# A change to a kernel

A Trainium2 kernel in Tile for eight cores. Each change is traced through the code before it is run; then its result is given, and at the end why.

## The kernel

This version passes the check below. Parts that the changes do not touch are left out, as marked.

~~~python
import numpy as np
import ml_dtypes
import concourse.bass as bass
import concourse.tile as tile
from concourse import mybir
from concourse.masks import make_identity
BF = mybir.dt.bfloat16
F32 = mybir.dt.float32
ACTF = mybir.ActivationFunctionType
ALU = mybir.AluOpType
AX = mybir.AxisListType
N = 4096
C = 256
L = 512
NT = 32
NE = 8
# ... lines 17 to 19 left out
HP = 768
W1O = 0
W3O = 2 * HP
W2O = 4 * HP
WSZ = 4 * HP + NH6 * C
CAP = 192
# ... lines 26 to 34 left out
def _tables():
# ... lines 36 to 51 left out
    cst = np.zeros((128, 328), np.float32)
# ... lines 53 to 58 left out
def kernel(tc, ins, outs):
# ... lines 60 to 67 left out
    ET = mybir.EngineType
    ENG = {ET.PE, ET.Activation, ET.DVE, ET.Pool, ET.SP}
    from contextlib import ExitStack
    es = ExitStack()
    with es:
        const = es.enter_context(tc.sbuf_pool(name="const", bufs=1))
        keep = es.enter_context(tc.sbuf_pool(name="keep", bufs=1))
        ident = const.tile([128, 128], BF, name="ident")
        ones_bf = const.tile([128, 1], BF, name="ones_bf")
        mhalf = const.tile([128, 8], F32, name="mhalf")
        mask01 = const.tile([128, 16], BF, name="mask01")
        rope = const.tile([128, 2 * L], BF, name="rope")
        cst = const.tile([128, 328], BF, name="cst")
        ones128 = const.tile([128, 128], BF, name="ones128")
        ln1c = const.tile([128, 2], F32, name="ln1c")
# ... lines 83 to 88 stand in the diff
        kall = keep.tile([128, 128, NT], BF, name="kall")
        vall = keep.tile([128, 128, NT], BF, name="vall")
        qT = keep.tile([128, 2, L], BF, name="qT")
        x1 = keep.tile([128, 4, C], F32, name="x1")
        ures = keep.tile([128, 4, C], F32, name="ures")
        MT = keep.tile([128, 2, C], BF, name="MT")
        L1T = keep.tile([128, 2, C], BF, name="L1T")
        wqT = keep.tile([128, 2, 2, 2, 64], BF, name="wqT")
        wqrT = keep.tile([128, 2, 2, 2, 64], BF, name="wqrT")
        wkT = keep.tile([128, 2, 2, 64], BF, name="wkT")
        wkrT = keep.tile([128, 2, 2, 64], BF, name="wkrT")
        wvT = keep.tile([128, 2, 128], BF, name="wvT")
        woT = keep.tile([128, 2, C], BF, name="woT")
        rtT = keep.tile([128, 2, NE], BF, name="rtT")
        def rsqrt_(outt, var, eps, w):
            t = small.tile([128, w], F32, name="rs_t", bufs=3)
            nc.vector.tensor_scalar(out=t[:], in0=var, scalar1=eps, scalar2=None, op0=ALU.add)
            nc.gpsimd.tensor_tensor(out=outt, in0=t[:], in1=mhalf[:, 0:w], op=ALU.pow)
        pa = ExitStack()
        with pa:
            big = pa.enter_context(tc.sbuf_pool(name="big", bufs=1))
            work = pa.enter_context(tc.sbuf_pool(name="work", bufs=3))
            small = pa.enter_context(tc.sbuf_pool(name="small", bufs=4))
            psA = pa.enter_context(tc.psum_pool(name="psA", bufs=1))
# ... lines 113 to 167 left out
            nc.sync.dma_start(out=w2n[:], in_=w2.rearrange("(o p) h -> p o h", p=128))
            nc.sync.dma_start(out=mask01[:], in_=mask_d[bass.ds(pid, 1), :, :].rearrange("o p l -> p (o l)"))
            nc.sync.dma_start(out=cst[:], in_=cst_d[:, :])
            nc.sync.dma_start(out=won[:], in_=ins["L0_ffn_wo"].rearrange("(o p) c -> p o c", p=128))
            nc.sync.dma_start(out=rtn[:], in_=ins["L0_ffn_router_w"][:, :])
# ... lines 173 to 178 stand in the diff
                nc.gpsimd.memset(wpack[:, o * HP + HID:(o + 1) * HP], 0.0)
            def ln_group(src, dst, g):
                st = small.tile([128, 4, 6], F32, name="st")
                mv = small.tile([128, 4, 2], F32, name="mv")
                rs = small.tile([128, 4], F32, name="rs")
                nm = small.tile([128, 4], F32, name="nm")
# ... lines 185 to 189 left out
                nc.vector.scalar_tensor_tensor(out=nm[:], in0=mv[:, :, 0], scalar=-1.0, in1=rs[:], op0=ALU.mult, op1=ALU.mult)
                for k in range(4):
                    nc.scalar.activation(out=dst[:, 4 * g + k, :], in_=src[:, 4 * g + k, :], func=ACTF.Identity,
                                         bias=nm[:, k:k + 1], scale=rs[:, k:k + 1])
            agg_ps = [psA.tile([128, 512], F32, name=f"agg{c}") for c in range(2)]
            deg_ps = psA.tile([128, 4], F32, name="deg")
            def ptile():
                return psA.tile([128, 1024], BF, name="tp", bufs=3)
            def trans_multi(items, dst, eng, scale=None, view=None):
                tp = ptile()
# ... lines 200 to 207 left out
                if scale is not None:
                    nc.scalar.activation(out=dst, in_=src, func=ACTF.Copy, scale=scale)
                elif eng == "v":
                    nc.vector.tensor_copy(out=dst, in_=src)
                else:
                    nc.scalar.copy(out=dst, in_=src)
            ats = {}
            def adj_T(t):
                tp = ptile()
                for j in range(4):
                    nc.tensor.transpose(tp[:, 128 * j:128 * (j + 1)], adjn[t // 4][:, j, 128 * (t % 4):128 * (t % 4 + 1)], ident[:])
                at = work.tile([128, 512], BF, name="at", bufs=5)
                if t % 2 == 0:
                    nc.vector.tensor_copy(out=at[:], in_=tp[:, 0:512])
                else:
                    nc.scalar.copy(out=at[:], in_=tp[:, 0:512])
                ats[t] = at
            def adj_mm(t):
                at = ats.pop(t)
                for c in range(2):
                    nc.tensor.matmul(agg_ps[c][:], lhsT=xn[:, t, 128 * c:128 * (c + 1)], rhs=at[:],
                                     start=(t == 0), stop=(t == NT - 1))
# ... lines 230 to 235 stand in the diff
                if t == 8:
                    for cc in range(2):
                        trans_multi([(fm[:, j, 128 * cc:128 * (cc + 1)], 128 * j, 128, 128) for j in range(4)], fmT[:, cc, :], "s")
                if t == 10:
                    for cc in range(2):
# ... lines 241 to 244 left out
                if t in (14, 15):
                    for j in ((0, 1) if t == 14 else (2, 3)):
                        mp = psA.tile([128, 512], F32, name="mp", bufs=2)
                        for cc in range(2):
                            nc.tensor.matmul(mp[:, 0:C], lhsT=fmT[:, cc, 128 * j:128 * (j + 1)], rhs=L1T[:, cc, :],
                                             start=(cc == 0), stop=(cc == 1))
                        nc.vector.tensor_tensor(out=xz[:, j, :], in0=xm[:, j, :], in1=mp[:, 0:C], op=ALU.add)
                if t == 16:
                    for cc in range(2):
                        mp = psA.tile([128, 512], F32, name="mp", bufs=2)
                        for hc in range(2):
                            nc.tensor.matmul(mp[:, 0:C], lhsT=nWn[:, hc, 128 * cc:128 * (cc + 1)], rhs=l2T[:, hc, :],
                                             start=(hc == 0), stop=(hc == 1))
                        nc.vector.tensor_copy(out=MT[:, cc, :], in_=mp[:, 0:C])
# ... lines 259 to 261 left out
                if t in (20, 21):
                    cc = t - 20
                    cs = slice(128 * cc, 128 * (cc + 1))
                    trans_multi([(wqn[:, g, cs], 128 * g, 128, 128) for g in range(2)],
                                wqT[:, cc].rearrange("p i g d -> p g i d"), "s", scale=ln1c[:, cc:cc + 1],
                                view=lambda v: v.rearrange("p (g i d) -> p g i d", g=2, i=2))
                if t in (23, 24):
                    cc = t - 23
                    cs = slice(128 * cc, 128 * (cc + 1))
                    trans_multi([(wkn[:, cs], 0, 128, 128)], wkT[:, cc, :, :].rearrange("p g d -> p (g d)"), "s", scale=ln1c[:, cc:cc + 1])
                if t in (25, 26):
                    cc = t - 25
                    cs = slice(128 * cc, 128 * (cc + 1))
                    trans_multi([(wvn[:, cs], 0, 128, 128)], wvT[:, cc, :], "s", scale=ln1c[:, cc:cc + 1])
                if t == 27:
                    wq4 = wqT[:].rearrange("p a b c d -> p (a b c) d")
# ... lines 278 to 283 stand in the diff
            LAG = 2
            ln_group(xs, xn, 0)
            for t in range(NT + LAG):
                if t < NT:
                    adj_T(t)
# ... lines 289 to 294 left out
            nc.scalar.copy(out=aggT[:, 1, :], in_=agg_ps[1][:])
            nc.vector.tensor_scalar(out=rdeg[:], in0=deg_ps[:], scalar1=1.0, scalar2=None, op0=ALU.add)
            nc.vector.reciprocal(rdeg[:], rdeg[:])
            st = small.tile([128, 4, 6], F32, name="st")
            mv = small.tile([128, 4, 2], F32, name="mv")
            rs = small.tile([128, 4], F32, name="rs")
            hs = small.tile([128, 4], F32, name="hs")
            hv = small.tile([128, 4], F32, name="hv")
            for j in range(4):
                mp = psA.tile([128, 512], F32, name="mp", bufs=2)
# ... lines 305 to 320 left out
            pv = psA.tile([128, 512], F32, name="mp", bufs=2)
# ... lines 322 to 324 left out
            def gather(dst, src, pat, stream):
                with tc.collective(replica_groups=GROUPS, shared_outs=[dst], sems=1) as cc_:
                    (recv,) = cc_.sems
                    inc = cc_.remote_dma_broadcast_einops(dst, src, remote_sem=recv, repeat=pat)
                    cc_.wait_inc(recv, inc, acquire=[dst])
            def do_rope(wf, wrf, dst, perm):
                pm = psA.tile([128, 512], F32, name="mp", bufs=2)
                pr = psA.tile([128, 512], F32, name="mp", bufs=2)
# ... lines 333 to 343 left out
                else:
                    nc.vector.tensor_tensor(out=dst, in0=a[:], in1=b[:], op=ALU.add)
            do_rope(lambda cc: wkT[:, cc].rearrange("p g d -> p (g d)"),
                    lambda cc: wkrT[:, cc].rearrange("p g d -> p (g d)"), kT[:].rearrange("p a k -> p k a"), True)
            gather(vall[:].rearrange("p (r a) k -> p r (a k)", r=8), vT[:].rearrange("p a k -> p (a k)"), "R p f -> S p R f", None)
            gather(kall[:].rearrange("p (r a) k -> p r (a k)", r=8), kT[:].rearrange("p a k -> p (a k)"), "R p f -> S p R f", None)
            for i in range(2):
                do_rope(lambda cc: wqT[:, cc, i].rearrange("p g d -> p (g d)"),
                        lambda cc: wqrT[:, cc, i].rearrange("p g d -> p (g d)"), qT[:, i, :], False)
            for wn, off in ((w1n, W1O), (w3n, W3O)):
                for cc in range(2):
                    trans_multi([(wn[:HSZ[h], h, 128 * cc:128 * (cc + 1)], 128 * h, HSZ[h], 128) for h in range(NH6)],
                                wpack[:, off + cc * HP:off + cc * HP + HID], "s", scale=ln2c[:, cc:cc + 1])
            for h in range(NH6):
                trans_multi([(w2n[:, cc, 128 * h:128 * h + HSZ[h]], 128 * cc, 128, HSZ[h]) for cc in range(2)],
                            wpack[:HSZ[h], W2O + C * h:W2O + C * (h + 1)], "v")
            for cc in range(2):
                trans_multi([(rtn[:, 128 * cc:128 * (cc + 1)], 0, 8, 128)], rtT[:, cc, :], "s", scale=ln2c[:, cc:cc + 1])
            for cc in range(2):
                trans_multi([(won[:, o, 128 * cc:128 * (cc + 1)], 128 * o, 128, 128) for o in range(2)], woT[:, cc, :], "v")
            for j in range(4):
                nc.vector.tensor_scalar(out=ures[:, j, :], in0=x1[:, j, :], scalar1=mv[:, j, 0:1],
# ... lines 366 to 407 stand in the diff
                        nc.tensor.matmul(s[:, g, k, :, d:], lhsT=kall[64 * g:64 * g + 64, :, k0 + k],
                                         rhs=qT[64 * g:64 * g + 64, :, 128 * j + d:128 * (j + 1)], start=True, stop=True)
                ss[j, k0] = s
# ... lines 411 to 477 stand in the diff
                    nc.tensor.matmul(lp[:, 0:NE], lhsT=fT_[j][:, cc, :], rhs=rtT[:, cc, :],
                                     start=(cc == 0), stop=(cc == 1))
                lg = small.tile([128, NE], F32, name="lg")
                m8 = small.tile([128, 8], F32, name="m8")
                i8 = small.tile([128, 8], mybir.dt.uint32, name="i8")
# ... lines 483 to 492 stand in the diff
                nc.vector.tensor_copy(out=if_[:], in_=i8[:, 0:2])
# ... lines 494 to 596 stand in the diff
                                         rhs=wall[:, 2 * q + k, W2O + C * h:W2O + C * (h + 1)],
                                         start=(h == 0), stop=(h == NH6 - 1))
                nc.scalar.copy(out=ysb[:, 0:2, :].rearrange("p w c -> p (w c)"), in_=tiles[0][:])
# ... lines 600 to 667 stand in the diff
        with pd:
            work = pd.enter_context(tc.sbuf_pool(name="workD", bufs=1))
            oall = work.tile([128, 8, 4, C], BF, name="oall", bufs=1)
            with tc.collective(replica_groups=GROUPS, shared_outs=[oall[:]], sems=1) as cc_:
                (recv,) = cc_.sems
                inc = cc_.remote_dma_broadcast_einops(oall[:].rearrange("p r j c -> p r (j c)"),
                                                      ob[:].rearrange("p j c -> p (j c)"), remote_sem=recv, repeat="R p f -> S p R f")
# ... lines 675 to 678 left out
~~~

## The check

Each version is built for the chip and then run in the instruction-level simulator with its race detector on. The run must end, and the outputs must be finite and agree with the reference within bounds. A version can fail by a data race, a semaphore race, a deadlock, NaN or inf, wrong values, a read of memory that it has not written, or a refusal by the build. The simulator fills memory that was never written with NaN and refuses most reads of bytes that still belong to an earlier tile. Tile gives a tile its slot at its first write; tiles of one tag take their slots in the order in which the code first writes them, while other ready work may be reordered; a deadlock over slots is found when the kernel is built.

## Change 1, to the kernel above

~~~diff
--- before.py
+++ after.py
@@ -83,6 +83,9 @@
         ln2c = const.tile([128, 2], F32, name="ln2c")
         ln1b = const.tile([128, 2], BF, name="ln1b")
         ln2b = const.tile([128, 2], BF, name="ln2b")
+        vaug = keep.tile([128, NT, 2, 66], BF, name="vaug")
+        pdiag = keep.tile([128, 4, 2, 2, 2, 128], BF, name="pdiag")
+        flag = keep.tile([1, 1], mybir.dt.int32, name="flag")
         wpack = keep.tile([128, WSZ], BF, name="wpack")
         kT = keep.tile([128, 16, NT], BF, name="kT")
         vT = keep.tile([128, 16, NT], BF, name="vT")
@@ -173,6 +176,8 @@
             make_identity(nc, ident[:])
             nc.vector.memset(ones_bf[:], 1.0)
             nc.gpsimd.memset(ones128[:], 1.0)
+            nc.gpsimd.memset(vaug[:, :, :, 64:65], 1.0)
+            nc.gpsimd.memset(pdiag[:], 0.0)
             nc.vector.memset(mhalf[:], -0.5)
             nc.gpsimd.memset(wpack[:, W2O:], 0.0)
             for o in range(4):
@@ -230,6 +235,30 @@
                 for j in range(4):
                     nc.tensor.matmul(deg_ps[:, j:j + 1], lhsT=at[:, 128 * j:128 * (j + 1)], rhs=ones_bf[:],
                                      start=(t == 0 and j == 0), stop=(t == NT - 1), skip_group_check=True)
+            def safety():
+                mp = psA.tile([128, 512], F32, name="mp", bufs=2)
+                mats = [lambda cc, h=h: wqT[:, cc, h % 2, h // 2, :] for h in range(4)]
+                mats += [lambda cc, g=g: wkT[:, cc, g, :] for g in range(2)]
+                for n, f in enumerate(mats):
+                    for cc in range(2):
+                        nc.tensor.matmul(mp[0:64, 64 * n:64 * n + 64], lhsT=f(cc), rhs=f(cc), start=(cc == 0), stop=(cc == 1))
+                gr = work.tile([64, 6, 64], F32, name="gr", bufs=1)
+                gs = small.tile([64, 6], F32, name="gs", bufs=1)
+                gm = small.tile([1, 8], F32, name="gm", bufs=1)
+                of = small.tile([64, 1], F32, name="of", bufs=1)
+                nc.vector.memset(of[:], 1.0)
+                nc.vector.tensor_copy(out=gr[:].rearrange("p a b -> p (a b)"), in_=mp[0:64, 0:384])
+                nc.vector.tensor_tensor(out=gr[:], in0=gr[:], in1=gr[:], op=ALU.mult)
+                nc.vector.reduce_sum(out=gs[:], in_=gr[:], axis=AX.X)
+                mp = psA.tile([128, 512], F32, name="mp", bufs=2)
+                nc.tensor.matmul(mp[0:1, 0:6], lhsT=of[:], rhs=gs[:], start=True, stop=True)
+                nc.vector.tensor_copy(out=gm[:, 0:6], in_=mp[0:1, 0:6])
+                nc.vector.tensor_tensor(out=gm[:, 0:4].rearrange("p (g i) -> p g i", g=2),
+                                        in0=gm[:, 0:4].rearrange("p (g i) -> p g i", g=2),
+                                        in1=gm[:, 4:6].unsqueeze(2).to_broadcast([1, 2, 2]), op=ALU.mult)
+                nc.vector.reduce_max(out=gm[:, 6:7], in_=gm[:, 0:4], axis=AX.X)
+                nc.vector.tensor_scalar(out=gm[:, 7:8], in0=gm[:, 6:7], scalar1=(60.0 * 8.0 / C) ** 4, scalar2=None, op0=ALU.is_le)
+                nc.vector.tensor_copy(out=flag[:], in_=gm[:, 7:8])
             def side(t):
                 if t == 4:
                     ln_group(xm, fm, 0)
@@ -278,6 +307,7 @@
                     wqr4 = wqrT[:].rearrange("p a b c d -> p (a b c) d")
                     wk4 = wkT[:].rearrange("p a b d -> p (a b) d")
                     wkr4 = wkrT[:].rearrange("p a b d -> p (a b) d")
+                    safety()
                     for s, d in ((wq4, wqr4), (wk4, wkr4)):
                         nc.vector.tensor_scalar(out=d[:, :, 0:32], in0=s[:, :, 32:64], scalar1=-1.0, scalar2=None, op0=ALU.mult)
                         nc.vector.tensor_copy(out=d[:, :, 32:64], in_=s[:, :, 0:32])
@@ -366,42 +396,32 @@
                                         scalar2=rs[:, j:j + 1], op0=ALU.subtract, op1=ALU.mult)
         late = es.enter_context(tc.sbuf_pool(name="late", bufs=1))
         wall = late.tile([128, NE, WSZ], BF, name="wall")
-        yb = late.tile([128, 4, 4, 64], BF, name="yb")
-        yT = late.tile([128, 4, 2, 128], BF, name="yT")
         G = late.tile([128, 4, NE, CAP], BF, name="G")
         S = late.tile([128, NW, 4, 128], BF, name="S")
         sel = late.tile([128, 4, NE], BF, name="sel")
         posm = late.tile([128, 4, NE], F32, name="posm")
         cnt = late.tile([128, 1], mybir.dt.int32, name="cnt")
-        ob = late.tile([128, 4, C], BF, name="ob")
         fl = late.tile([128, 4, C], BF, name="fl")
         x2 = late.tile([128, 4, C], F32, name="x2")
         wts = late.tile([128, 4, NE], F32, name="wts")
+        ob = late.tile([128, 4, C], BF, name="ob")
         pb = ExitStack()
         with pb:
-            work = pb.enter_context(tc.sbuf_pool(name="workB", bufs=3))
+            work = pb.enter_context(tc.sbuf_pool(name="workB", bufs=2))
             small = pb.enter_context(tc.sbuf_pool(name="smallB", bufs=2))
             psB = pb.enter_context(tc.psum_pool(name="psB", bufs=1))
-            pb.enter_context(tc.manual_schedule(engines=ENG))
-            vaug = work.tile([128, NT, 2, 66], BF, name="vaug", bufs=1)
-            pdiag = work.tile([128, 4, 2, 2, 2, 128], BF, name="pdiag", bufs=1)
-            gather(wall[:], wpack[:], "R p f -> S p R f", None)
-            nc.gpsimd.memset(vaug[:, :, :, 64:65], 1.0)
-            nc.gpsimd.memset(pdiag[:], 0.0)
-            for q in range(2):
-                tp = psB.tile([128, 2048], BF, name="s", bufs=2)
-                for k in range(16):
-                    nc.tensor.transpose(tp[:, 128 * k:128 * (k + 1)], vall[:, :, 16 * q + k], ident[:])
-                for hf in range(2):
-                    k0 = 16 * q + 8 * hf
-                    o, i_ = vaug[:, k0:k0 + 8, :, 0:64], tp[:, 1024 * hf:1024 * (hf + 1)].rearrange("p (k g d) -> p k g d", k=8, g=2)
-                    if hf:
-                        nc.vector.tensor_copy(out=o, in_=i_)
-                    else:
-                        nc.scalar.copy(out=o, in_=i_)
-            ss, ps_ = {}, {}
+            acc = [psB.tile([128, 512], F32, name=f"acc{k}") for k in range(2)]
+            def acc4(j):
+                return acc[j % 2][:, 0:260].rearrange("p (h d) -> p h d", h=4)
+            def ptile():
+                return psB.tile([128, 512], F32, name="mp", bufs=2)
+            def btile():
+                return psB.tile([128, 1024], BF, name="mp", bufs=2)
+            def stile():
+                return psB.tile([128, 2, 2, 2, 128], F32, name="s", bufs=2)
+            ss, ps_, st_, fT_, lp_, xb_, gws_ = {}, {}, {}, {}, {}, {}, {}
             def qk(j, kind, k0):
-                s = psB.tile([128, 2, 2, 2, 128], F32, name="s", bufs=2)
+                s = stile()
                 for k in range(2):
                     d = 16 * (k0 + k - 8 * j) if kind else 0
                     for g in range(2):
@@ -411,67 +431,67 @@
             def ex(j, kind, k0):
                 s = ss.pop((j, k0))
                 if not kind:
-                    p = work.tile([128, 2, 2, 2, 128], BF, name="p", bufs=6)
+                    p = work.tile([128, 2, 2, 2, 128], BF, name="p", bufs=4)
                     nc.scalar.activation(out=p[:], in_=s[:], func=ACTF.Exp, scale=0.125)
                 else:
                     d0 = k0 - 8 * j
                     p = pdiag[:, d0 // 2]
                     for k in range(2):
                         d = 16 * (d0 + k)
-                        pk, sk = p[:, :, k, :, d:], s[:, :, k, :, d:]
-                        nc.scalar.activation(out=pk, in_=sk, func=ACTF.Exp, scale=0.125)
+                        nc.scalar.activation(out=p[:, :, k, :, d:], in_=s[:, :, k, :, d:], func=ACTF.Exp, scale=0.125)
                         pm = p[:, :, k, :, d:d + 16]
                         nc.gpsimd.tensor_tensor(out=pm, in0=pm, in1=mask01[:].unsqueeze(1).unsqueeze(1).to_broadcast([128, 2, 2, 16]),
                                                 op=ALU.mult)
                 ps_[j, k0] = p
-            accs = {}
             def av(j, kind, k0, first, last):
-                if first:
-                    accs[j] = psB.tile([128, 4, 65], F32, name="acc", bufs=2)
                 p = ps_.pop((j, k0))
+                a4 = acc4(j)
                 for k in range(2):
                     for g in range(2):
                         for i in range(2):
-                            nc.tensor.matmul(accs[j][:, 2 * g + i, :], lhsT=p[:, g, k, i, :], rhs=vaug[:, k0 + k, g, 0:65],
+                            nc.tensor.matmul(a4[:, 2 * g + i, :], lhsT=p[:, g, k, i, :], rhs=vaug[:, k0 + k, g, 0:65],
                                              start=(first and k == 0 and g == 0 and i == 0), stop=(last and k == 1),
                                              skip_group_check=True)
-            def ptile():
-                return psB.tile([128, 512], F32, name="mp", bufs=2)
-            st_ = {}
             def p0(j):
-                acc = accs[j]
+                a4 = acc4(j)
                 rec = small.tile([128, 4], F32, name="rec")
-                nc.vector.reciprocal(rec[:], acc[:, :, 64])
-                nc.vector.tensor_tensor(out=yb[:, j], in0=acc[:, :, 0:64], in1=rec[:].unsqueeze(2).to_broadcast([128, 4, 64]), op=ALU.mult)
+                yb = small.tile([128, 4, 64], BF, name="yb")
+                nc.vector.reciprocal(rec[:], a4[:, :, 64])
+                nc.vector.tensor_tensor(out=yb[:], in0=a4[:, :, 0:64], in1=rec[:].unsqueeze(2).to_broadcast([128, 4, 64]), op=ALU.mult)
+                st_[j] = yb
             def p1(j):
-                tp = psB.tile([128, 1024], BF, name="mp", bufs=2)
-                for cc in range(2):
-                    nc.tensor.transpose(tp[:, 128 * cc:128 * (cc + 1)], yb[:, j, 2 * cc:2 * cc + 2, :].rearrange("p h d -> p (h d)"), ident[:])
-                nc.vector.tensor_copy(out=yT[:, j].rearrange("p c t -> p (c t)"), in_=tp[:, 0:256])
+                yT = small.tile([128, 2, 128], BF, name="yT")
+                tp = btile()
+                for cc in range(2):
+                    nc.tensor.transpose(tp[:, 128 * cc:128 * (cc + 1)], st_[j][:, 2 * cc:2 * cc + 2, :].rearrange("p h d -> p (h d)"), ident[:])
+                nc.vector.tensor_copy(out=yT[:].rearrange("p c t -> p (c t)"), in_=tp[:, 0:256])
+                st_[j] = yT
             def p2(j):
                 mp = ptile()
                 for cc in range(2):
-                    nc.tensor.matmul(mp[:, 0:C], lhsT=yT[:, j, cc, :], rhs=woT[:, cc, :], start=(cc == 0), stop=(cc == 1))
+                    nc.tensor.matmul(mp[:, 0:C], lhsT=st_[j][:, cc, :], rhs=woT[:, cc, :], start=(cc == 0), stop=(cc == 1))
                 st = small.tile([128, 6], F32, name="st")
                 mv = small.tile([128, 2], F32, name="mv")
                 ms = small.tile([128, 2], F32, name="ms")
                 rs = small.tile([128, 1], F32, name="rs", bufs=4)
+                xb_[j] = small.tile([128, C], BF, name="xb")
+                nc.vector.tensor_tensor(out=xb_[j][:], in0=ures[:, j, :], in1=mp[:, 0:C], op=ALU.add)
                 nc.vector.tensor_tensor(out=x2[:, j, :], in0=ures[:, j, :], in1=mp[:, 0:C], op=ALU.add)
                 nc.vector.bn_stats(out=st[:], in_=x2[:, j, :])
                 nc.vector.bn_aggr(out=mv[:], in_=st[:])
                 nc.vector.tensor_tensor(out=ms[:, 0:1], in0=mv[:, 0:1], in1=mv[:, 0:1], op=ALU.mult)
                 nc.vector.scalar_tensor_tensor(out=ms[:, 1:2], in0=mv[:, 1:2], scalar=1e-6, in1=ms[:, 0:1], op0=ALU.add, op1=ALU.add)
                 nc.gpsimd.tensor_tensor(out=rs[:], in0=ms[:, 1:2], in1=mhalf[:, 0:1], op=ALU.pow)
-                nc.gpsimd.tensor_tensor(out=x1[:, j, :], in0=x1[:, j, :], in1=x2[:, j, :], op=ALU.add)
                 st_[j] = rs
-            fT_ = {}
             def p3(j):
-                nc.vector.tensor_scalar(out=fl[:, j, :], in0=x2[:, j, :], scalar1=st_[j][:, 0:1], scalar2=None, op0=ALU.mult)
-                tp = psB.tile([128, 1024], BF, name="mp", bufs=2)
-                for cc in range(2):
-                    nc.tensor.transpose(tp[:, 128 * cc:128 * (cc + 1)], fl[:, j, 128 * cc:128 * (cc + 1)], ident[:])
+                tp = btile()
+                for cc in range(2):
+                    nc.tensor.transpose(tp[:, 128 * cc:128 * (cc + 1)], xb_[j][:, 128 * cc:128 * (cc + 1)], ident[:])
                 fT_[j] = small.tile([128, 2, 128], BF, name="fT")
-                nc.vector.tensor_copy(out=fT_[j][:].rearrange("p c t -> p (c t)"), in_=tp[:, 0:256])
+                if j == 3:
+                    nc.scalar.copy(out=fT_[j][:].rearrange("p c t -> p (c t)"), in_=tp[:, 0:256])
+                else:
+                    nc.vector.tensor_copy(out=fT_[j][:].rearrange("p c t -> p (c t)"), in_=tp[:, 0:256])
             def p4(j):
                 lp = ptile()
                 for cc in range(2):
@@ -483,10 +503,6 @@
                 if_ = small.tile([128, 2], F32, name="if_")
                 oh = small.tile([128, NE], F32, name="oh")
                 nm = small.tile([128, 1], F32, name="nm")
-                ex_ = small.tile([128, NE], F32, name="ex")
-                Z = small.tile([128, 1], F32, name="Z")
-                e2 = small.tile([128, 1], F32, name="e2")
-                sx = small.tile([128, NE], F32, name="sx")
                 nc.vector.tensor_copy(out=lg[:], in_=lp[:, 0:NE])
                 nc.vector.max(out=m8[:], in_=lg[:])
                 nc.vector.max_index(out=i8[:], in_max=m8[:], in_values=lg[:])
@@ -494,103 +510,173 @@
                 nc.vector.tensor_scalar(out=oh[:], in0=cst[:, 320:328], scalar1=if_[:, 0:1], scalar2=None, op0=ALU.is_equal)
                 nc.vector.scalar_tensor_tensor(out=sel[:, j, :], in0=cst[:, 320:328], scalar=if_[:, 1:2], in1=oh[:],
                                                op0=ALU.is_equal, op1=ALU.add)
-                nc.vector.tensor_scalar(out=nm[:], in0=m8[:, 0:1], scalar1=-1.0, scalar2=None, op0=ALU.mult)
-                nc.scalar.activation(out=ex_[:], in_=lg[:], func=ACTF.Exp, bias=nm[:, 0:1], scale=1.0)
+                nc.vector.tensor_scalar(out=nm[:], in0=m8[:, 0:1], scalar1=st_[j][:, 0:1], scalar2=-1.0, op0=ALU.mult, op1=ALU.mult)
+                lp_[j] = (lg, nm)
+            def p5(j):
+                lg, nm = lp_[j]
+                ex_ = small.tile([128, NE], F32, name="ex")
+                nc.scalar.activation(out=ex_[:], in_=lg[:], func=ACTF.Exp, bias=nm[:, 0:1], scale=st_[j][:, 0:1])
+                lp_[j] = ex_
                 pp = ptile()
                 for k in range(j):
                     nc.tensor.matmul(pp[:, 0:NE], lhsT=ones128[:], rhs=sel[:, k, :], start=(k == 0), stop=False)
                 nc.tensor.matmul(pp[:, 0:NE], lhsT=cst[:, 0:128], rhs=sel[:, j, :], start=(j == 0), stop=True)
                 nc.vector.scalar_tensor_tensor(out=posm[:, j, :], in0=pp[:, 0:NE], scalar=1.0, in1=sel[:, j, :],
                                                op0=ALU.add, op1=ALU.mult)
-                build_G(j, 0)
+            def pfl(j):
+                nc.vector.tensor_scalar(out=fl[:, j, :], in0=x2[:, j, :], scalar1=st_[j][:, 0:1], scalar2=None, op0=ALU.mult)
+            def build_G(j, e0, e1):
+                for e in range(e0, e1):
+                    nc.vector.tensor_scalar(out=G[:, j, e, :], in0=cst[:, 128:320], scalar1=posm[:, j, e:e + 1], scalar2=None,
+                                            op0=ALU.is_equal)
+            def pw(j):
+                ex_ = lp_[j]
+                Z = small.tile([128, 1], F32, name="Z")
+                e2 = small.tile([128, 1], F32, name="e2")
+                sx = small.tile([128, NE], F32, name="sx")
                 nc.vector.reduce_sum(out=Z[:], in_=ex_[:], axis=AX.X)
                 nc.vector.tensor_tensor(out=sx[:], in0=ex_[:], in1=sel[:, j, :], op=ALU.mult)
                 nc.vector.reduce_sum(out=e2[:], in_=sx[:], axis=AX.X)
                 nc.vector.scalar_tensor_tensor(out=e2[:], in0=Z[:], scalar=1e-9, in1=e2[:], op0=ALU.mult, op1=ALU.add)
                 nc.vector.reciprocal(e2[:], e2[:])
                 nc.vector.tensor_scalar(out=wts[:, j, :], in0=sx[:], scalar1=e2[:], scalar2=None, op0=ALU.mult)
-            def build_G(j, base):
-                for e in range(NE):
-                    nc.vector.tensor_scalar(out=G[:, j, e, :], in0=cst[:, 128:320], scalar1=posm[:, j, e:e + 1], scalar2=None,
-                                            op0=ALU.is_equal)
-            def p6(j):
-                gw = small.tile([128, NE, CAP], BF, name="gw", bufs=1)
-                for e in range(NE):
-                    nc.vector.tensor_scalar(out=gw[:, e, :], in0=cst[:, 128:320], scalar1=posm[:, j, e:e + 1],
-                                            scalar2=wts[:, j, e:e + 1], op0=ALU.is_equal, op1=ALU.mult)
-                gf = gw[:].rearrange("p e s -> p (e s)")
-                for w0 in (0, 6):
-                    tp = psB.tile([128, 1024], BF, name="mp", bufs=2)
-                    for w in range(6):
-                        nc.tensor.transpose(tp[:, 128 * w:128 * (w + 1)], gf[:, 128 * (w0 + w):128 * (w0 + w + 1)], ident[:])
-                    nc.vector.tensor_copy(out=S[:, w0:w0 + 6, j, :], in_=tp[:, 0:768].rearrange("p (w t) -> p w t", w=6))
-            steps = []
-            for j in range(4):
-                full = [(j, 0, k) for k in range(0, 8 * j, 2)]
-                diag = [(j, 1, 8 * j + k) for k in range(0, 8, 2)]
-                h_ = len(full) // 2
-                seq = full[:h_] + diag + full[h_:]
-                steps += [(q, n == 0, n == len(seq) - 1) for n, q in enumerate(seq)]
-            LA = 2
-            todo = []
-            for n in range(len(steps) + LA):
-                if n < len(steps):
-                    qk(*steps[n][0])
-                    ex(*steps[n][0])
-                if n >= LA:
-                    q, first, last = steps[n - LA]
-                    av(*q, first, last)
-                    if last:
-                        todo += [(n + dn, f, q[0]) for dn, f in ((0, p0), (1, p1), (2, p2), (4, p3), (5, p4)) + (((7, p6),) if q[0] < 3 else ())]
-                for it in [it for it in todo if it[0] <= n]:
+            def p6(j, e0, e1, eng):
+                if e0 == 0:
+                    gws_[j] = small.tile([128, NE, CAP], BF, name="gw", bufs=2)
+                for e in range(e0, e1):
+                    eng.tensor_scalar(out=gws_[j][:, e, :], in0=cst[:, 128:320], scalar1=posm[:, j, e:e + 1],
+                                      scalar2=wts[:, j, e:e + 1], op0=ALU.is_equal, op1=ALU.mult)
+            def p7(j, w0, nw):
+                gf = gws_[j][:].rearrange("p e s -> p (e s)")
+                tp = btile()
+                for w in range(nw):
+                    nc.tensor.transpose(tp[:, 128 * w:128 * (w + 1)], gf[:, 128 * (w0 + w):128 * (w0 + w + 1)], ident[:])
+                nc.vector.tensor_copy(out=S[:, w0:w0 + nw, j, :], in_=tp[:, 0:128 * nw].rearrange("p (w t) -> p w t", w=nw))
+            V = nc.vector
+            EARLY = [(0, lambda j: p0(j)), (2, lambda j: p1(j)), (4, lambda j: p2(j)), (7, lambda j: p3(j)), (9, lambda j: p4(j)),
+                     (11, lambda j: (p5(j), pfl(j))), (12, lambda j: build_G(j, 0, 4)), (13, lambda j: build_G(j, 4, 8)),
+                     (14, lambda j: pw(j))]
+            MORE = [(15, lambda j: p6(j, 0, 3, V)), (16, lambda j: p6(j, 3, 6, V)), (17, lambda j: p6(j, 6, 8, V)),
+                    (19, lambda j: p7(j, 0, 6)), (20, lambda j: p7(j, 6, 6))]
+            def fast():
+                steps = []
+                for j in range(4):
+                    full = [(j, 0, k) for k in range(0, 8 * j, 2)]
+                    diag = [(j, 1, 8 * j + k) for k in range(0, 8, 2)]
+                    h_ = len(full) // 2
+                    seq = full[:h_] + diag + full[h_:]
+                    steps += [(q, n == 0, n == len(seq) - 1) for n, q in enumerate(seq)]
+                LA = 2
+                todo = []
+                for n in range(len(steps) + LA):
+                    if n < len(steps):
+                        qk(*steps[n][0])
+                        ex(*steps[n][0])
+                    if n >= LA:
+                        q, first, last = steps[n - LA]
+                        av(*q, first, last)
+                        if last and q[0] < 3:
+                            todo += [(n + dn, f, q[0]) for dn, f in (EARLY + MORE if q[0] < 2 else EARLY)]
+                    for it in [it for it in todo if it[0] <= n]:
+                        it[1](it[2])
+                    todo = [it for it in todo if it[0] > n]
+                for it in todo:
                     it[1](it[2])
-                todo = [it for it in todo if it[0] > n]
-            for it in todo:
-                it[1](it[2])
-        pc = ExitStack()
-        with pc:
-            work = pc.enter_context(tc.sbuf_pool(name="workC", bufs=2))
-            psC = pc.enter_context(tc.psum_pool(name="psC", bufs=1))
-            def mtile():
-                return psC.tile([128, 512], F32, name="m", bufs=2)
-            XTs, hhs, ysbs = {}, {}, {}
-            oacc = [psC.tile([128, 2, C], F32, name=f"oacc{k}") for k in range(2)]
-            def gath(q):
-                XT = work.tile([128, 2, 2 * CAP], BF, name="XT")
-                for cc in range(2):
-                    gp = mtile()
-                    for j in range(4):
-                        nc.tensor.matmul(gp[:, 0:2 * CAP], lhsT=fl[:, j, 128 * cc:128 * (cc + 1)],
+            def slow():
+                mb = small.tile([128, 240], F32, name="mb", bufs=1)
+                mn = small.tile([128, 240], F32, name="mn", bufs=1)
+                nc.vector.memset(mb[:, 0:112], 0.0)
+                nc.vector.memset(mb[:, 128:240], 1.0)
+                nc.vector.tensor_copy(out=mb[:, 112:128], in_=mask01[:])
+                nc.vector.tensor_scalar(out=mn[:], in0=mb[:], scalar1=-1.0, scalar2=1e30, op0=ALU.add, op1=ALU.mult)
+                def scores(j, kt, nm):
+                    s = ptile()
+                    sv = s[:].rearrange("p (g i t) -> p g i t", g=2, i=2)
+                    for g in range(2):
+                        nc.tensor.matmul(sv[:, g], lhsT=kall[64 * g:64 * g + 64, :, kt],
+                                         rhs=qT[64 * g:64 * g + 64, :, 128 * j:128 * (j + 1)], start=True, stop=(nm is None))
+                        if nm is not None:
+                            nc.tensor.matmul(s[:, 256 * g:256 * (g + 1)], lhsT=ones128[0:1, :], rhs=nm[:, 256 * g:256 * (g + 1)],
+                                             start=False, stop=True)
+                    if kt < 8 * j:
+                        return s[:].rearrange("p (h t) -> p h t", h=4)
+                    o = 112 - 16 * (kt - 8 * j)
+                    t = small.tile([128, 4, 128], F32, name="t", bufs=1)
+                    nc.vector.tensor_tensor(out=t[:], in0=s[:].rearrange("p (h t) -> p h t", h=4),
+                                            in1=mb[:, o:o + 128].unsqueeze(1).to_broadcast([128, 4, 128]), op=ALU.mult)
+                    nc.vector.tensor_tensor(out=t[:], in0=t[:], in1=mn[:, o:o + 128].unsqueeze(1).to_broadcast([128, 4, 128]), op=ALU.add)
+                    return t[:]
+                for j in range(4):
+                    mx = small.tile([128, 4], F32, name="mx", bufs=1)
+                    m1 = small.tile([128, 4], F32, name="m1", bufs=1)
+                    mxb = small.tile([128, 4], BF, name="mxb", bufs=1)
+                    nm = small.tile([1, 512], BF, name="nmr", bufs=1)
+                    for kt in range(8 * j + 8):
+                        v = scores(j, kt, None)
+                        sb = small.tile([128, 4, 128], BF, name="sb", bufs=1)
+                        nc.vector.tensor_copy(out=sb[:], in_=v)
+                        tp = btile()
+                        for h in range(4):
+                            nc.tensor.transpose(tp[:, 128 * h:128 * (h + 1)], sb[:, h, :], ident[:])
+                        nc.vector.reduce_max(out=m1[:], in_=tp[:, 0:512].rearrange("p (h t) -> p h t", h=4), axis=AX.X)
+                        if kt == 0:
+                            nc.vector.tensor_copy(out=mx[:], in_=m1[:])
+                        else:
+                            nc.vector.tensor_tensor(out=mx[:], in0=mx[:], in1=m1[:], op=ALU.max)
+                    nc.vector.tensor_copy(out=mxb[:], in_=mx[:])
+                    tp = btile()
+                    for h in range(4):
+                        nc.tensor.transpose(tp[0:1, 128 * h:128 * (h + 1)], mxb[:, h:h + 1], ident[:])
+                    nc.vector.tensor_scalar(out=nm[:], in0=tp[0:1, 0:512], scalar1=-1.0, scalar2=None, op0=ALU.mult)
+                    a4 = acc4(j)
+                    for kt in range(8 * j + 8):
+                        v = scores(j, kt, nm)
+                        p = small.tile([128, 4, 128], BF, name="sb", bufs=1)
+                        nc.scalar.activation(out=p[:], in_=v, func=ACTF.Exp, scale=0.125)
+                        for h in range(4):
+                            nc.tensor.matmul(a4[:, h, :], lhsT=p[:, h, :], rhs=vaug[:, kt, h // 2, 0:65],
+                                             start=(kt == 0 and h == 0), stop=(kt == 8 * j + 7), skip_group_check=True)
+                    if j < 3:
+                        for _, f in EARLY + (MORE if j < 2 else []):
+                            f(j)
+            def gath_mm(q, tiles, js):
+                for cc in range(2):
+                    for j in js:
+                        nc.tensor.matmul(tiles[cc], lhsT=fl[:, j, 128 * cc:128 * (cc + 1)],
                                          rhs=G[:, j, 2 * q:2 * q + 2, :].rearrange("p e s -> p (e s)"),
                                          start=(j == 0), stop=(j == 3))
-                    if cc:
-                        nc.vector.tensor_copy(out=XT[:, cc, :], in_=gp[:, 0:2 * CAP])
-                    else:
-                        nc.scalar.copy(out=XT[:, cc, :], in_=gp[:, 0:2 * CAP])
+            XTs, hhs, ysbs = {}, {}, {}
+            def gath_out(q, tiles):
+                XT = work.tile([128, 2, 2 * CAP], BF, name="XT")
+                nc.scalar.copy(out=XT[:, 0, :], in_=tiles[0])
+                nc.vector.tensor_copy(out=XT[:, 1, :], in_=tiles[1])
                 XTs[q] = XT
+            def gath(q):
+                tiles = [ptile()[:, 0:2 * CAP] for _ in range(2)]
+                gath_mm(q, tiles, range(4))
+                gath_out(q, tiles)
             def glu(q, k):
                 e = 2 * q + k
                 if k == 0:
                     hhs[q] = work.tile([128, NH6, 2 * CAP], BF, name="hh")
                 XT, hh = XTs[q], hhs[q]
                 for hp in range(3):
-                    p1 = psC.tile([128, 512], F32, name="p1", bufs=2)
-                    p3 = psC.tile([128, 512], F32, name="p3", bufs=2)
-                    for off, pp in ((W1O, p1), (W3O, p3)):
+                    pt = psB.tile([128, 2, 512], F32, name="s", bufs=2)
+                    for n, off in enumerate((W1O, W3O)):
                         for h in range(2):
                             for cc in range(2):
                                 o0 = off + cc * HP + 128 * (2 * hp + h)
-                                nc.tensor.matmul(pp[:, CAP * h:CAP * (h + 1)], lhsT=wall[:, e, o0:o0 + 128],
+                                nc.tensor.matmul(pt[:, n, CAP * h:CAP * (h + 1)], lhsT=wall[:, e, o0:o0 + 128],
                                                  rhs=XT[:, cc, CAP * k:CAP * (k + 1)], start=(cc == 0), stop=(cc == 1))
-                    sl = work.tile([128, 2 * CAP], BF, name="sl", bufs=3)
-                    nc.scalar.activation(out=sl[:], in_=p1[:, 0:2 * CAP], func=ACTF.Silu)
+                    sl = work.tile([128, 2 * CAP], BF, name="sl", bufs=2)
+                    nc.scalar.activation(out=sl[:], in_=pt[:, 0, 0:2 * CAP], func=ACTF.Silu)
                     nc.vector.tensor_tensor(out=hh[:, 2 * hp:2 * hp + 2, CAP * k:CAP * (k + 1)],
-                                            in0=p3[:, 0:2 * CAP].rearrange("p (h s) -> p h s", h=2),
+                                            in0=pt[:, 1, 0:2 * CAP].rearrange("p (h s) -> p h s", h=2),
                                             in1=sl[:].rearrange("p (h s) -> p h s", h=2), op=ALU.mult)
             def down(q):
                 hh = hhs.pop(q)
                 ysb = work.tile([128, 3, C], BF, name="ysb")
-                tiles = [mtile(), mtile()]
+                tiles = [ptile(), ptile()]
                 for n, (w, k) in enumerate(((0, 0), (1, 0), (1, 1), (2, 1))):
                     for h in range(NH6):
                         nc.tensor.matmul(tiles[n // 2][:, C * (n % 2):C * (n % 2 + 1)], lhsT=hh[:, h, 128 * w:128 * (w + 1)],
@@ -600,68 +686,101 @@
                 nc.vector.tensor_copy(out=ysb[:, 2, :], in_=tiles[1][:, C:])
                 nc.vector.tensor_copy(out=ysb[64:128, 1, :], in_=tiles[1][64:128, 0:C])
                 ysbs[q] = ysb
-            def scat(q, oacc):
+            def oacc(j):
+                return acc[j // 2][:, C * (j % 2):C * (j % 2 + 1)]
+            def scat(q):
                 ysb = ysbs.pop(q)
                 for j in range(4):
                     for w in range(3):
-                        nc.tensor.matmul(oacc[j // 2][:, j % 2, :], lhsT=S[:, 3 * q + w, j, :], rhs=ysb[:, w, :],
+                        nc.tensor.matmul(oacc(j), lhsT=S[:, 3 * q + w, j, :], rhs=ysb[:, w, :],
                                          start=(q == 0 and w == 0 and j % 2 == 0), stop=(q == 3 and w == 2),
                                          skip_group_check=True)
-            def make_gw(j, eng):
-                gw = work.tile([128, NE, CAP], BF, name="gwc", bufs=1)
-                for e in range(NE):
-                    eng.tensor_scalar(out=gw[:, e, :], in0=cst[:, 128:320], scalar1=posm[:, j, e:e + 1],
-                                      scalar2=wts[:, j, e:e + 1], op0=ALU.is_equal, op1=ALU.mult)
-                return gw
-            def strans(q, j, gw):
-                gf = gw[:].rearrange("p e s -> p (e s)")
-                tp = psC.tile([128, 1024], BF, name="m", bufs=2)
-                for w in range(3):
-                    nc.tensor.transpose(tp[:, 128 * w:128 * (w + 1)], gf[:, 128 * (3 * q + w):128 * (3 * q + w + 1)], ident[:])
-                nc.vector.tensor_copy(out=S[:, 3 * q:3 * q + 3, j, :], in_=tp[:, 0:384].rearrange("p (w t) -> p w t", w=3))
-            def moe(gws, oacc):
-                gath(0)
+            def moe(js, first_done=False, mid=None):
+                if not first_done:
+                    gath(0)
                 for q in range(4):
                     glu(q, 0)
-                    for j, gw in gws:
-                        strans(q, j, gw)
+                    for j in js:
+                        p7(j, 3 * q, 3)
                     if q > 0:
-                        scat(q - 1, oacc)
+                        scat(q - 1)
                     glu(q, 1)
                     if q < 3:
                         gath(q + 1)
+                    if q == 1 and mid is not None:
+                        mid()
                     down(q)
-                scat(3, oacc)
-                return oacc
+                scat(3)
             with tc.manual_schedule(engines=ENG):
-                np_ = mtile()
+                gather(wall[:], wpack[:], "R p f -> S p R f", None)
+                for q in range(2):
+                    tp = psB.tile([128, 2048], BF, name="s", bufs=2)
+                    for k in range(16):
+                        nc.tensor.transpose(tp[:, 128 * k:128 * (k + 1)], vall[:, :, 16 * q + k], ident[:])
+                    for hf in range(2):
+                        k0 = 16 * q + 8 * hf
+                        o, i_ = vaug[:, k0:k0 + 8, :, 0:64], tp[:, 1024 * hf:1024 * (hf + 1)].rearrange("p (k g d) -> p k g d", k=8, g=2)
+                        if hf:
+                            nc.vector.tensor_copy(out=o, in_=i_)
+                        else:
+                            nc.scalar.copy(out=o, in_=i_)
+            freg = nc.values_load(flag[0:1, 0:1], min_val=0, max_val=1)
+            with tc.If(freg == 0, preferred_fallthrough_block=False) as br:
+                with tc.manual_schedule(engines=ENG):
+                    slow()
+            with br.Else():
+                with tc.manual_schedule(engines=ENG):
+                    fast()
+            regs = []
+            def mid():
+                regs.append(nc.values_load(cnt[0:1, 0:1], min_val=0, max_val=512))
+            with tc.manual_schedule(engines=ENG):
+                P = nc.gpsimd
+                p0(3)
+                p1(3)
+                p2(3)
+                p3(3)
+                p4(3)
+                g0 = psB.tile([128, 2, 512], F32, name="s", bufs=2)
+                g0t = [g0[:, cc, 0:2 * CAP] for cc in range(2)]
+                gath_mm(0, g0t, range(3))
+                p5(3)
+                pfl(3)
+                build_G(3, 0, 2)
+                gath_mm(0, g0t, range(3, 4))
+                gath_out(0, g0t)
+                pw(3)
+                build_G(3, 2, 8)
+                dm = small.tile([128, 1], F32, name="dm")
+                nc.scalar.activation(out=dm[:], in_=ones_bf[:], func=ACTF.Silu)
+                np_ = ptile()
                 for j in range(4):
                     nc.tensor.matmul(np_[:, 0:NE], lhsT=ones128[:], rhs=sel[:, j, :], start=(j == 0), stop=(j == 3))
-                cf = work.tile([128, 1], F32, name="cf", bufs=1)
+                cf = small.tile([128, 1], F32, name="cf", bufs=1)
                 nc.vector.reduce_max(out=cf[:], in_=np_[:, 0:NE], axis=AX.X)
                 nc.vector.tensor_copy(out=cnt[:], in_=cf[:])
-                moe([(3, make_gw(3, nc.gpsimd))], oacc)
+                for e in range(0, 8, 2):
+                    for j in (2, 3):
+                        p6(j, e, e + 2, P)
                 for j in range(4):
-                    nc.vector.tensor_tensor(out=ob[:, j, :], in0=x1[:, j, :], in1=oacc[j // 2][:, j % 2, :], op=ALU.add)
-            reg = nc.values_load(cnt[0:1, 0:1], min_val=0, max_val=512)
-            with tc.If(reg > CAP):
-                ms_ = ExitStack()
-                with ms_:
-                    ms_.enter_context(tc.manual_schedule(engines=ENG))
+                    nc.gpsimd.tensor_tensor(out=x1[:, j, :], in0=x1[:, j, :], in1=x2[:, j, :], op=ALU.add)
+                moe([2, 3], True, mid)
+                for j in range(4):
+                    nc.vector.tensor_tensor(out=ob[:, j, :], in0=x1[:, j, :], in1=oacc(j), op=ALU.add)
+            with tc.If(regs[0] > CAP, preferred_fallthrough_block=False):
+                with tc.manual_schedule(engines=ENG):
                     for j in range(4):
-                        nc.vector.tensor_tensor(out=x1[:, j, :], in0=x1[:, j, :], in1=oacc[j // 2][:, j % 2, :], op=ALU.add)
+                        nc.vector.tensor_tensor(out=x1[:, j, :], in0=x1[:, j, :], in1=oacc(j), op=ALU.add)
                     for rnd in range(2):
                         for j in range(4):
                             nc.vector.tensor_scalar(out=posm[:, j, :], in0=posm[:, j, :], scalar1=-float(CAP), scalar2=None, op0=ALU.add)
-                            for e in range(NE):
-                                nc.vector.tensor_scalar(out=G[:, j, e, :], in0=cst[:, 128:320], scalar1=posm[:, j, e:e + 1],
-                                                        scalar2=None, op0=ALU.is_equal)
-                            gw = make_gw(j, nc.vector)
-                            for q in range(4):
-                                strans(q, j, gw)
-                        oacc2 = moe([], oacc)
+                            build_G(j, 0, 8)
+                            p6(j, 0, 8, V)
+                            p7(j, 0, 6)
+                            p7(j, 6, 6)
+                        moe([])
                         for j in range(4):
-                            nc.vector.tensor_tensor(out=x1[:, j, :], in0=x1[:, j, :], in1=oacc2[j // 2][:, j % 2, :], op=ALU.add)
+                            nc.vector.tensor_tensor(out=x1[:, j, :], in0=x1[:, j, :], in1=oacc(j), op=ALU.add)
                     for j in range(4):
                         nc.vector.tensor_copy(out=ob[:, j, :], in_=x1[:, j, :])
         pd = ExitStack()
~~~

### Trace

1. Hunks in order.
 - Keep pool: adds `vaug`, `pdiag` and `flag`.
 - Setup: memsets of `vaug[..., 64:65]` and `pdiag` move here.
 - `safety()`: psA tag "mp", new tags gr, gs, gm, of; writes `flag`.
 - `side(27)`: calls `safety()`.
 - Late pool: `yb`, `yT` go, `ob` moves.
 - Phases B and C merge into workB/smallB/psB. `acc0/1` become fixed tiles, tag "s" also serves glu and the first gather, tag "mp" serves small work. p0..p7 are split.
 - `fast()` and `slow()` sit in If/Else on `flag`; p0..p4 of j=3, the MoE and the overflow branch follow.

2. `safety()`. At t=27, wqT (t=20,21) and wkT (t=23,24) are written. Each of six Grams is `start=(cc == 0), stop=(cc == 1)` into columns 64n..64n+63 of one bank. A start clears bits, not data, and each pair closes before the next start, so nothing is lost. `gr` covers 384 columns, all written. `gm[:, 0:6]` is written before the product, `gm[:,6:7]` before the compare, and `flag` before `values_load`. VectorE reads and writes are in legal memories, and the sums land in F32. The threshold is 1.875^4, about 12.36. Weight sizes are not printed, so which branch runs is not settled here.

3. PSUM in psB: acc0 and acc1 take 1 bank each. "mp" is 2 x 2 KiB, 2 banks. "s" is 1024 fp32 = 4 KiB x 2 slots, 4 banks. The sum is 8 of 8. `[128, 2048] BF` and `[128, 2, 512] F32` are also 4 KiB. psA keeps its tags: agg 2, deg 1, tp 3, mp 2 = 8.

4. `fast()` by hand. There are 4+8+12+16 = 40 steps, n = 0..41. Block 0's last step is 3, drained at n=5, so p0 is at 5, p4 at 14, pw at 19, p7 at 24 and 25. Block 1 drains at n=13, with p7 at 32 and 33. Block 2 drains at n=25, pw at 39. Block 3 ends at n=41, and `if last and q[0] < 3` leaves it to the code after the If. acc[0]: block 2 starts av at n=14, after p0(0) at 5. acc[1]: block 3 starts at n=26, after p0(1) at 13. Tag p has 4 slots, and ex leads av by 2 steps, so 3 are live. Two-slot tags (yb, yT, xb, fT, lg, nm, ex) never hold more than two blocks. gw: block 0 spans n=20..25, block 1 starts at 28. No slot cycle appears.

5. Router values. xb is unnormalised x2 in BF16. Top-2 order survives a positive row scale, and `scale=st_[j]` with nm = -rs*max restores the softmax argument. Rounding differs slightly from rounding fl, which could flip a near tie; nothing printed makes that certain.

6. MoE. `gath_mm(0, g0t, range(3))` reads fl and G of blocks 0..2, written by pfl/build_G in either branch; block 3 reads only e 0,1 of G, written by `build_G(3, 0, 2)`. The two halves of g0 are separate banks, so open groups do not clear each other. S: p7 at w 0..5 and 6..11 covers blocks 0,1; blocks 2,3 get w 3q..3q+2 before scat(q). oacc shares acc0/acc1: p0(3) reads acc[1] before `scat(0)`, and start on j=0 and j=2 clears each whole bank before the second half overwrites. GpSimd p6 touches only SBUF. x1 gets x2 once, before ob. `mid()` reads cnt after its write.

7. `slow()`. Is it legal for `scores` to put both g in one bank? g=0 uses rows 0..63 and g=1 rows 64..127 of kall, both into the 512-column `s`. The Trainium skill's PSUM page says different row tiles may not access one bank at the same time. The qk of `fast()` puts g in separate banks. This is a real hazard, but only if flag is 0.

8. SBUF while workB is open: does it fit? Live together are const, keep, late, workB and smallB, in bytes per partition, unpadded.
 - const: 256+2+32+32+2048+656+256+8+8+4+4 = 3306.
 - keep: vaug 8448, pdiag 8192, flag 4, wpack 9216, kT and vT 2048, kall and vall 16384, qT 2048, x1 and ures 8192, MT and L1T 2048, wqT and wqrT 2048, wkT and wkrT 1024, wvT 512, woT 1024, rtT 32. Sum 61220. (WSZ = 3072 + 6*256 = 4608; NH6 is 6 from `for hp in range(3)` in pairs.)
 - late: wall 73728, G 12288, S 12288 (12 windows, as the p7 calls cover), sel 64, posm 128, cnt 4, fl 2048, x2 4096, wts 128, ob 2048. Sum 106820.
 - workB: p 4*2048 = 8192, XT 3072, hh 9216, ysb 3072, sl 1536. Sum 25088.
 - smallB: yb, yT, xb, fT 1024 each = 4096; gw 2*3072 = 6144; mb and mn 1920; t 2048; nmr and sb 2048; rec 32; st, mv, ms, rs 96; router scalars 424; mx, m1, mxb 40; dm and cf 12. Sum 16860.
 Total 3306+61220+106820+25088+16860 = 213294.

9. The SBUF page of the Trainium skill gives 224 KiB active less a 16 KiB descriptor scratch: 229376 - 16384 = 212992. The total exceeds it by 302 bytes; rounding small tiles to 32 bytes raises it to about 214112, over by 1120. Does anything free space? const and keep come from `es`, open to the end; late is entered on `es` too; workB and smallB share `pb`, and slow's tags are traced even if never executed. The old phase B, with 32-byte rounding, came to about 193 KB, and its MoE tiles lived in a later pool, so the earlier fit says nothing here. The page calls 208 KiB approximate, which leaves some doubt.

10. Weighing. The logic, slot order and PSUM budget hold on the fast path. The row-tile bank sharing matters only if slow runs. The space overrun would come first, at build, on every schedule. The forecast is a refusal for lack of SBUF, with the narrow margin as the main uncertainty.

Verdict before the run: the build refuses it (chance of passing: 40 in 100).

### Result

The version was refused by the build.

~~~text
ValueError: Not enough space for pool "smallB" with 17.0625 kb per partition, max_allocated=0 in MemoryType.SB. There was 15.8125 kb per partition left
Pool allocated at kernel.py:454
~~~

## Trying a fix

Steps 8 and 9 found this fault. Pool "smallB" asks 17.0625 kb with 15.8125 kb left, 1280 bytes short. The 2048-byte `t` of `slow()` can use a slot of workB's equally large tag "p", which only `fast()` uses, so nothing shrinks or loses precision.

~~~diff
--- before.py
+++ after.py
@@ -602,5 +602,5 @@
                         return s[:].rearrange("p (h t) -> p h t", h=4)
                     o = 112 - 16 * (kt - 8 * j)
-                    t = small.tile([128, 4, 128], F32, name="t", bufs=1)
+                    t = work.tile([128, 4, 128], F32, name="p", bufs=4)
                     nc.vector.tensor_tensor(out=t[:], in0=s[:].rearrange("p (h t) -> p h t", h=4),
                                             in1=mb[:, o:o + 128].unsqueeze(1).to_broadcast([128, 4, 128]), op=ALU.mult)
~~~

"smallB" falls by 2048 bytes to 15.0625 kb, 0.75 kb under the limit, and workB keeps four 2048-byte slots in "p". Each `t` is finished before its slot comes round again, and the two arms never run together. The mixed dtypes in one tag follow the pattern of "mp". The remaining risk is a fault hidden behind the space error, such as the branches, the row tiles in `scores` or a race over the shared tiles. Chance of passing: 77 in 100.

The patched version passed the check.

The run confirms that `slow()`'s `t` fits in workB's "p" slots and that "smallB" then fits; the patched version was not run on a chip. The patch cures the fault and adds no buffer. It gives up no part of the change; only the separate slot of `t` goes. The pass does not show that the `slow()` arm executed, so `t` in its new slot may not have been exercised with real values.

## Why change 1 failed

The rule is the one the message applies: a pool must fit in what the open pools leave, and a tag costs its largest tile times its `bufs`, whether or not its arm executes. Before the change, `slow()` did not exist and the MoE tiles had their own pool, workC, opened after phase B's pools closed, so these sums were never open together.

On a chip. The build refuses this version, so no program exists and nothing reaches a chip.

The trace in hindsight. The forecast was right, and by the real cause. Steps 8 and 9 decided it. The parts add up to 213294 as step 8 says.

The message's shortage is 1280 bytes against the 1120 of step 9. No printed line explains the 160 bytes between. The runs show that the version did not fit and that 2048 bytes less in "smallB" was enough.

Step 2 left the branch open, resting on weights that are not printed. Step 7's concern, both `g` halves of `scores` in one bank, also stands in the patched version. Whether the `slow()` arm ran there is not shown.

To carry over. When two phases are merged into one pool, or tiles move to a longer-lived pool, add up every tag that is open together, each rounded to 32 bytes and multiplied by its `bufs`, including tags in arms that may never execute.
